# A change to a kernel

A Trainium2 kernel in Tile for eight cores. Each change is traced through the code before it is run; then its result is given, and at the end why.

## The inputs

From the reference program:

~~~python
kernel_name = 'mk_adaln_d1_jaxref_r4_58890e'
_drawn_inputs = setup_float32
def setup_float32(seed: int=0):
    np.random.seed(seed)
    _w = jnp.asarray
    def _L0_attn_setup():
        import jax, jax.numpy as jnp
        import numpy as np
        B, T, EMB, HEADS = (4, 512, 256, 16)
        CHUNK = EMB // HEADS
        key = jax.random.key(0)
        kx, kq, kk, kv, ku = jax.random.split(key, 5)
        s = CHUNK ** (-0.5)
        return {'x': jax.random.normal(kx, (B, T, EMB), jnp.float32), 'Wq': jax.random.normal(kq, (CHUNK, CHUNK), jnp.float32) * s, 'Wk': jax.random.normal(kk, (CHUNK, CHUNK), jnp.float32) * s, 'Wv': jax.random.normal(kv, (CHUNK, CHUNK), jnp.float32) * s, 'Wu': jax.random.normal(ku, (EMB, EMB), jnp.float32) * EMB ** (-0.5), 'bu': jnp.zeros((EMB,), jnp.float32)}
    _L0_attn_in = _L0_attn_setup()
    def _L0_ffn_setup():
        import jax, jax.numpy as jnp
        import numpy as np
        E = 16
        K = 4
        NG = 4
        TG = 2
        SCALE = 2.5
        NORM_TOPK = True
        H = 256
        I = 128
        SH_I = I * 2
        B, S = (2, 512)
        key = jax.random.key(0)
        ks = jax.random.split(key, 9)
        def w(k, shape, fan_in):
            return jax.random.normal(k, shape, jnp.float32) * (1.0 / np.sqrt(fan_in))
        return {'hidden_states': jax.random.normal(ks[0], (B, S, H), jnp.float32), 'gate_w': w(ks[1], (E, H), H), 'gate_bias': jnp.zeros((E,), jnp.float32), 'Wg': w(ks[2], (E, I, H), H), 'Wu': w(ks[3], (E, I, H), H), 'Wd': w(ks[4], (E, H, I), I), 'Ws_g': w(ks[5], (SH_I, H), H), 'Ws_u': w(ks[6], (SH_I, H), H), 'Ws_d': w(ks[7], (H, SH_I), SH_I)}
    _L0_ffn_in = _L0_ffn_setup()
    _L0_c = _w((lambda *s: np.random.randn(*s).astype(np.float32) * 0.05)(1, 256))
    _L0_wmod = _w((lambda *s: np.random.randn(*s).astype(np.float32) * 0.05)(256, 6 * 256) * 256 ** (-0.5))
    _d = {'L0_attn_x': _L0_attn_in['x'], 'L0_attn_Wq': _L0_attn_in['Wq'], 'L0_attn_Wk': _L0_attn_in['Wk'], 'L0_attn_Wv': _L0_attn_in['Wv'], 'L0_attn_Wu': _L0_attn_in['Wu'], 'L0_attn_bu': _L0_attn_in['bu'], 'L0_ffn_gate_w': _L0_ffn_in['gate_w'], 'L0_ffn_gate_bias': _L0_ffn_in['gate_bias'], 'L0_ffn_Wg': _L0_ffn_in['Wg'], 'L0_ffn_Wu': _L0_ffn_in['Wu'], 'L0_ffn_Wd': _L0_ffn_in['Wd'], 'L0_ffn_Ws_g': _L0_ffn_in['Ws_g'], 'L0_ffn_Ws_u': _L0_ffn_in['Ws_u'], 'L0_ffn_Ws_d': _L0_ffn_in['Ws_d'], 'L0_c': _L0_c, 'L0_wmod': _L0_wmod}
    _x0 = _d['L0_attn_x']
    _d['L0_attn_x'] = jax.random.normal(jax.random.fold_in(jax.random.key(0), 1), (1, 4096, 256), dtype=_x0.dtype)
    del _x0
    return _d
def setup_float32(seed=0):
    import zlib
    import numpy as np
    out = dict(_drawn_inputs(seed))
    spreads = {'L0_attn_bu': (0.0, 0.1), 'L0_ffn_gate_bias': (0.0, 0.1)}
    factors = {}
    for name, (base, spread) in spreads.items():
        noise = np.random.default_rng([zlib.crc32(name.encode()), seed]).standard_normal(out[name].shape)
        drawn = base * np.exp(spread * noise) if base else spread * noise
        out[name] = jnp.asarray(drawn.astype(out[name].dtype))
    for name, factor in factors.items():
        out[name] = (out[name] * factor).astype(out[name].dtype)
    return out
def setup_inputs():
    return {k: jnp.asarray(v).astype(jnp.bfloat16) for k, v in setup_float32(0).items()}
~~~

## The kernel

This version passes the check below. Parts that the changes do not touch are left out, as marked.

~~~python
from contextlib import ExitStack
import numpy as np
import ml_dtypes
from concourse import mybir, bass
from concourse.libnrt import (
    PhysicalAddress,
    get_dma_mask_from_physical,
    logical_to_physical_core_id,
)
ACT = mybir.ActivationFunctionType
ALU = mybir.AluOpType
AX = mybir.AxisListType
F32 = mybir.dt.float32
BF = mybir.dt.bfloat16
I32 = mybir.dt.int32
PE = mybir.EngineType.PE
POOL = mybir.EngineType.Pool
T, D, H, C = 4096, 256, 16, 16
NB = 32
NQ = 512
E = 16
I = 128
# ... lines 23 to 54 left out
def kernel(tc, ins, outs):
    nc = tc.nc
    V, S, G, P, SP = nc.vector, nc.scalar, nc.gpsimd, nc.tensor, nc.sync
# ... lines 58 to 64 left out
    with (
        tc.sbuf_pool(name="cst", bufs=1) as cst,
        tc.sbuf_pool(name="wk", bufs=2) as wk,
        tc.sbuf_pool(name="wst", bufs=24) as wst,
        tc.sbuf_pool(name="wks", bufs=3) as wks,
        tc.sbuf_pool(name="w1", bufs=1) as w1,
        tc.sbuf_pool(name="qpool", bufs=8) as qpool,
        tc.sbuf_pool(name="hpool", bufs=1) as hpool,
# ... lines 73 to 87 stand in the diff
                where[b] = (pi, j)
        region = ExitStack()
        region.enter_context(tc.manual_schedule(engines=ALL))
# ... lines 91 to 109 stand in the diff
            wqkv = cst.tile([16, 3, 16], BF, name="wqkv")
            for i, n in enumerate(["L0_attn_Wq", "L0_attn_Wk", "L0_attn_Wv"]):
                G.dma_start(out=wqkv[:, i, :], in_=ins[n][:, :])
            gbias = cst.tile([1, 16], BF, name="gbias")
# ... lines 114 to 143 stand in the diff
                    KT[pi] = ka[:, ko : ko + 512 * len(pc)].rearrange("p (b g t) -> p b g t", g=4, t=128)
                    ko += 512 * len(pc)
                else:
                    KT[pi] = cst.tile([128, len(pc), 4, 128], BF, name=f"K{pi}")[:]
            def fill_v(eng, pi):
                v32 = VP[pi][:].rearrange("p b h c -> p (b h c)").bitcast(I32).rearrange("p (b c) -> p b c", c=16)
# ... lines 150 to 159 stand in the diff
            ql = cst.tile([128, 2, 8, 32], BF, name="ql")
            G.memset(ql[:], 0.0)
            wqr = cst.tile([16, 8, 16], BF, name="wqr")
# ... lines 163 to 169 stand in the diff
                    return wst.tile([128, 8], F32, name="ln")[:, 0:n]
                R = {}
                d, v, sm_, w, y, yk, t = (nt() for _ in range(7))
                R["mean"], R["r"] = nt(), nt()
                fs = [
                    lambda: V.tensor_tensor(out=d, in0=st[:, :, 1], in1=st[:, :, 4], op=ALU.subtract),
                    lambda: V.tensor_tensor(out=v, in0=st[:, :, 2], in1=st[:, :, 5], op=ALU.add),
                    lambda: V.scalar_tensor_tensor(out=d, in0=d, scalar=64.0, in1=d, op0=ALU.mult, op1=ALU.mult),
                    lambda: V.tensor_tensor(out=sm_, in0=st[:, :, 1], in1=st[:, :, 4], op=ALU.add),
                    lambda: V.scalar_tensor_tensor(out=w, in0=d, scalar=256 * 1e-5, in1=v, op0=ALU.add, op1=ALU.add),
                    lambda: V.tensor_scalar(out=R["mean"], in0=sm_, scalar1=0.5, scalar2=None, op0=ALU.mult),
                    lambda: V.tensor_scalar(
                        out=y.bitcast(I32), in0=w.bitcast(I32), scalar1=-0.5, scalar2=1597463007.0, op0=ALU.mult, op1=ALU.add),
# ... lines 183 to 185 left out
                    lambda: V.scalar_tensor_tensor(out=t, in0=w, scalar=-4.2, in1=w, op0=ALU.add, op1=ALU.mult),
                    lambda: V.scalar_tensor_tensor(out=t, in0=t, scalar=7.0, in1=w, op0=ALU.add, op1=ALU.mult),
                    lambda: V.scalar_tensor_tensor(out=R["r"], in0=t, scalar=-7.0, in1=yk, op0=ALU.add, op1=ALU.mult),
                ]
                if want_nb:
                    R["nb"] = nt()
                    fs.append(lambda: V.scalar_tensor_tensor(
                        out=R["nb"], in0=sm_, scalar=-0.5, in1=R["r"], op0=ALU.mult, op1=ALU.mult))
                return fs, R
            def weave(main, fill, at):
                for i, f in enumerate(main):
                    f()
                    if i in at and fill:
                        fill.pop(0)()
                while fill:
                    fill.pop(0)()
            th = w1.tile([1, 256], F32, name="th")
            S.activation(out=th[:], in_=crow[:], func=ACT.Tanh, scale=0.5)
            sc_c = w1.tile([1, 256], F32, name="sc_c")
            scb = w1.tile([1, 256], BF, name="scb")
# ... lines 206 to 215 stand in the diff
            pre = pre_es.enter_context(tc.psum_pool(name="pre", bufs=1))
            ctp, amp, colp, mr0, mr1, mr2, misc, ztp = (pre.tile([128, 512], F32, name=f"pre{i}") for i in range(8))
            for k in range(2):
                P.matmul(ctp[:, k * 128 : (k + 1) * 128], lhsT=scb[:, k * 128 : (k + 1) * 128], rhs=one11[:], start=True, stop=True, skip_group_check=True)
            P.matmul(amp[:, 0:256], lhsT=wqr[:].rearrange("p h c -> p (h c)"), rhs=wkr[:, 0].rearrange("p h c -> p (h c)"), start=True, stop=True, skip_group_check=True)
            cT = cst.tile([128, 2, 128], BF, name="cT")
            S.copy(out=cT[:], in_=ctp[:, 0:256].rearrange("p (k m) -> p k m", k=2))
            for j in range(4):
                for k in range(2):
                    P.matmul(colp[:, j : j + 1], lhsT=wmod[:, k, 128 * j : 128 * j + 128], rhs=cT[:, k, 0:1], start=(k == 0), stop=(k == 1))
            for k in range(2):
                P.matmul(mr0[:], lhsT=cT[:, k, :], rhs=wmod[:, k, 0:512], start=(k == 0), stop=(k == 1))
            modr = cst.tile([128, 1536], F32, name="modr")
# ... lines 229 to 235 stand in the diff
                P.matmul(mr1[:], lhsT=cT[:, k, :], rhs=wmod[:, k, 512:1024], start=(k == 0), stop=(k == 1))
            for j in range(4):
                for k in range(2):
                    c0 = 768 + 128 * j
# ... lines 240 to 250 stand in the diff
                lambda: V.tensor_tensor(
                    out=bmA[:], in0=amp[:, 0:256].rearrange("p (h c) -> p h c", h=8)[:, :, 0:16],
                    in1=bm.rearrange("p (h c) -> p h c", h=8)[:, :, 0:16], op=ALU.mult),
                lambda: V.tensor_copy(out=mcol[:, 0:2], in_=colp[:, 0:2]),
                lambda: V.tensor_scalar(out=mcol[:, 2:4], in0=colp[:, 2:4], scalar1=1.0, scalar2=None, op0=ALU.add),
            ], (6, 9, 10))
            rq, mq = R0["r"], R0["mean"]
            zq = w1.tile([128, 4, D], BF, name="zq")
            def v_write(pi, j, r, mean):
                V.tensor_scalar(
                    out=VP[pi][:, j, :, 0:16], in0=xp[pi][j].rearrange("p (h c) -> p h c", h=16),
                    scalar1=mean, scalar2=r, op0=ALU.subtract, op1=ALU.mult)
            def k_dma(pi):
                SP.dma_start_transpose(
                    out=KT[pi].rearrange("p b g t -> p (b g) t"), in_=VP[pi][:].rearrange("p b h c -> p (b h c)"))
            zt = ztp[:].bitcast(BF)
            zqT = hpool.tile([128, 2, NQ], BF, name="hT")
            def zq_write(k):
                for t in range(4):
                    c = slice(k * 128, (k + 1) * 128)
                    V.tensor_scalar(out=zq[:, t, c], in0=xq[:, t, c], scalar1=mq[:, t : t + 1], scalar2=rq[:, t : t + 1], op0=ALU.subtract, op1=ALU.mult)
# ... lines 272 to 289 stand in the diff
            def q_mm(g, dst):
# ... lines 291 to 309 stand in the diff
                stt = wk.tile([128, 8, 6], F32, name="st_k")
                stats = [
                    (lambda c=c, pi=pi, j=j: V.bn_stats(out=stt[:, c, :], in_=xp[pi][j])) for c, (pi, j) in enumerate(cols)
# ... lines 313 to 315 left out
                for c, (pi, j) in enumerate(cols):
                    def f(c=c, pi=pi, j=j):
                        last = j == len(pieces[pi]) - 1
                        v_write(pi, j, R["r"][:, c : c + 1], R["mean"][:, c : c + 1])
                        if last:
                            k_dma(pi)
                            ready.add(pi)
                    writes.append(f)
                return stats, chain, writes
            def prep_all():
# ... lines 326 to 329 left out
                for bi in range(1, 6):
                    nxt = prep_lists(bi + 1) if bi < 5 else ([], [], [])
                    fill = list(nxt[0])
                    for i, f in enumerate(chain):
                        f()
                        if bi > 1 and i in (5, 6, 8, 9, 10, 11) and fill:
                            fill.pop(0)()
# ... lines 337 to 341 left out
                    while fill:
                        fill.pop(0)()
# ... lines 344 to 346 left out
                            f()
                            yield
                    stats, chain, writes = nxt
# ... lines 350 to 357 stand in the diff
            wgT = cst.tile([128, 2, 18, I], BF, name="wgT")
            wuT = cst.tile([128, 2, 18, I], BF, name="wuT")
            wdT = cst.tile([128, 18, D], BF, name="wdT")
            gwT = cst.tile([128, 2, 16], BF, name="gwT")
            def late_loads():
                G.dma_start(out=bu[:], in_=ins["L0_attn_bu"][None, :])
                G.dma_start(out=cw[:, 512:2560], in_=cb_d[:, 512:2560])
            def weight_transposes():
                SP.dma_start_transpose(out=wu_T[:], in_=ins["L0_attn_Wu"][:, :])
                SP.dma_start_transpose(out=gwT[:], in_=ins["L0_ffn_gate_w"][:, :])
                for n, sn, dst in (("Wg", "Ws_g", wgT), ("Wu", "Ws_u", wuT)):
                    SP.dma_start_transpose(
                        out=dst[:, :, 0:16, :].rearrange("p k e i -> p k (e i)"),
                        in_=ins["L0_ffn_" + n].rearrange("e i h -> (e i) h"))
                    SP.dma_start_transpose(
                        out=dst[:, :, 16:18, :].rearrange("p k e i -> p k (e i)"), in_=ins["L0_ffn_" + sn][:, :])
                SP.dma_start_transpose(
                    out=wdT[:, 0:16, :].rearrange("p e d -> p (e d)").unsqueeze(1), in_=ins["L0_ffn_Wd"].rearrange("e h i -> (e h) i"))
                SP.dma_start_transpose(out=wdT[:, 16:18, :], in_=ins["L0_ffn_Ws_d"][:, :])
            gaB = cst.tile([128, D], F32, name="gaB")
            gbB = cst.tile([128, D], F32, name="gbB")
            gbI = cst.tile([128, 2, D], BF, name="gbI")
            wuv = cst.tile([128, 4, D], BF, name="wuv")
            vl = w1.tile([128, 2, 256], BF, name="vl")
            oh = w1.tile([1, 128], BF, name="oh")
            def clampg(dst, src):
                ab = w1.tile([128, D], F32, name="cg")
                sg_ = w1.tile([128, D], F32, name="cs")
                V.tensor_scalar(out=ab[:], in0=src, scalar1=-1.0, scalar2=None, op0=ALU.mult)
                V.tensor_tensor(out=ab[:], in0=src, in1=ab[:], op=ALU.max)
                V.tensor_scalar(out=sg_[:], in0=src, scalar1=0.0, scalar2=2.0, op0=ALU.is_ge, op1=ALU.mult)
                V.tensor_scalar(out=sg_[:], in0=sg_[:], scalar1=-1.0, scalar2=None, op0=ALU.add)
                V.scalar_tensor_tensor(out=dst[:], in0=ab[:], scalar=0.25, in1=sg_[:], op0=ALU.max, op1=ALU.mult)
            def mod_cols():
                V.tensor_scalar(out=mcol[:, 6:8], in0=mcol[:, 6:8], scalar1=1.0, scalar2=None, op0=ALU.add)
# ... lines 393 to 395 left out
                V.tensor_tensor(
                    out=rvm[:], in0=rvr[:].rearrange("p (h c) -> p h c", h=8)[:, :, 0:16],
                    in1=bm.rearrange("p (h c) -> p h c", h=8)[:, :, 0:16], op=ALU.mult)
                V.memset(vl[:], 0.0)
                V.scalar_tensor_tensor(
                    out=vl[:].rearrange("p k (h c) -> p k h c", h=8)[:, :, :, 0:16],
                    in0=modr[:, 256:512].rearrange("p (k h c) -> p k h c", k=2, h=8), scalar=1.0,
                    in1=bc(rvm[:].unsqueeze(1), [128, 2, 8, 16]), op0=ALU.add, op1=ALU.mult)
                V.tensor_tensor(
                    out=ut[:],
                    in0=modr[:, 0:256].rearrange("p (k h c) -> p k h c", k=2, h=8),
                    in1=bc(rvm[:].unsqueeze(1), [128, 2, 8, 16]), op=ALU.mult)
                V.tensor_reduce(out=uc[:], in_=ut[:].rearrange("p k h c -> p k (h c)"), axis=AX.X, op=ALU.add)
                for k in range(2):
# ... lines 410 to 423 stand in the diff
                V.tensor_scalar(out=gbh[:], in0=gbiasB[:], scalar1=0.5, scalar2=None, op0=ALU.add)
                V.memset(tri[:], 0.0)
                for j in range(4):
# ... lines 427 to 431 left out
            flag = cst.tile([1, 1], I32, name="flag")
            flags = []
            def guard_max(g):
                V.tensor_reduce(out=qm[:, g : g + 1], in_=Q[g][:], axis=AX.X, op=ALU.max)
                V.tensor_reduce(out=qm[:, 4 + g : 5 + g], in_=Q[g][:], axis=AX.X, op=ALU.min)
            def guard_flag():
                qb = w1.tile([128, 8], BF, name="qb")
                V.tensor_scalar(out=qb[:, 0:4], in0=qm[:, 0:4], scalar1=Q_SAFE, scalar2=None, op0=ALU.is_gt)
                V.tensor_scalar(out=qb[:, 4:8], in0=qm[:, 4:8], scalar1=-Q_SAFE, scalar2=None, op0=ALU.is_lt)
                q1 = w1.tile([128, 1], F32, name="q1")
# ... lines 442 to 450 stand in the diff
                    skip_runtime_bounds_check_because="a comparison wrote 0 or 1, and only a branch reads it"))
            def gb_diag():
                router_consts()
                V.memset(gbI[:], 0.0)
                for k in range(2):
                    V.tensor_tensor(out=gbI[:, k, k * 128 : (k + 1) * 128], in0=ident, in1=gbB[:, k * 128 : (k + 1) * 128], op=ALU.mult)
            def fold_wd(j):
# ... lines 458 to 537 stand in the diff
                V.transpose(ot[:].rearrange("p a b -> p (a b)"), acc[:])
                rl = wk.tile([128, 16, 1], F32, name="rl")
                V.reciprocal(out=rl[:], in_=ot[:, :, 16:17])
                om = wk.tile([128, 16, 32], BF, name="om")
# ... lines 542 to 567 stand in the diff
            for ci in range(NCH):
# ... lines 569 to 583 stand in the diff
                    if next(prep, "end") == "end":
                        prepping = False
# ... lines 586 to 598 stand in the diff
                    finish_group(acc, On[ci // nch])
            psab_es.close()
            region.close()
        fin = [cst.tile([128, D], BF, name=f"fin{t}") for t in range(4)]
        def tail():
            S.activation(out=warm[:], in_=warm[:], func=ACT.Silu)
            ta_es = ExitStack()
            pta = ta_es.enter_context(tc.psum_pool(name="pta", bufs=1))
            x1 = cst.tile([128, 4, D], F32, name="x1")
            st2 = wk.tile([128, 8, 6], F32, name="st_k")
            ap_ = [pta.tile([128, 512], F32, name=f"ap{t}")[:, 0:256] for t in range(4)]
            for t in range(4):
                P.matmul(ap_[t], lhsT=ident, rhs=xq[:, t, :], start=True, stop=False)
                for g in range(3):
                    P.matmul(ap_[t], lhsT=On[g][:, t * 128 : (t + 1) * 128], rhs=wuv[:, g, :], start=False, stop=False)
            for t in range(4):
                P.matmul(ap_[t], lhsT=On[3][:, t * 128 : (t + 1) * 128], rhs=wuv[:, 3, :], start=False, stop=True)
                V.bn_stats(out=st2[:, t, :], in_=ap_[t])
# ... lines 617 to 619 left out
            hT = hpool.tile([128, 2, NQ], BF, name="hT")
            zt2 = [pta.tile([128, 1024], BF, name=f"zt{k}") for k in range(2)]
            z2 = []
            for t in range(4):
                z = cst.tile([128, D], BF, name=f"z2{t}")
                if t % 2 == 0:
                    V.tensor_scalar(out=z[:], in0=ap_[t], scalar1=R2["mean"][:, t : t + 1], scalar2=R2["r"][:, t : t + 1], op0=ALU.subtract, op1=ALU.mult)
                else:
                    S.activation(out=z[:], in_=ap_[t], func=ACT.Identity, scale=R2["r"][:, t : t + 1], bias=R2["nb"][:, t : t + 1])
                z2.append(z)
            for k in range(2):
                for t in (0, 2, 1, 3):
                    P.transpose(zt2[k][:, t * 128 : (t + 1) * 128], z2[t][:, k * 128 : (k + 1) * 128], ident)
            V.tensor_scalar(out=hT[:, 0, :], in0=zt2[0][:, 0:512], scalar1=mcol[:, 6:7], scalar2=mcol[:, 4:5], op0=ALU.mult, op1=ALU.add)
            S.activation(out=hT[:, 1, :], in_=zt2[1][:, 0:512], func=ACT.Identity, scale=mcol[:, 7:8], bias=mcol[:, 5:6])
            for t in range(4):
                S.copy(out=x1[:, t, :], in_=ap_[t])
            ta_es.close()
            tb_es = ExitStack()
            py = tb_es.enter_context(tc.psum_pool(name="py", bufs=1))
            ph = tb_es.enter_context(tc.psum_pool(name="ph", bufs=3))
            def hgu(e):
                hp = ph.tile([128, 2, 512], F32, name="hp")
                for j, w in enumerate((wgT, wuT)):
                    for k in range(2):
                        P.matmul(hp[:, j, :], lhsT=w[:, k, e, :], rhs=hT[:, k, :], start=(k == 0), stop=(k == 1))
                return hp
            def silu(hp):
                sl = wks.tile([128, NQ], BF, name="sl")
                S.activation(out=sl[:], in_=hp[:, 0, :], func=ACT.Silu)
                return sl
            lg = tile_v()
            for t in range(4):
                for k in range(2):
                    P.matmul(lg[:, t * 16 : t * 16 + 16], lhsT=hT[:, k, t * 128 : (t + 1) * 128], rhs=gwT[:, k, :], start=(k == 0), stop=(k == 1), skip_group_check=True)
            th4 = wk.tile([128, 4, 16], F32, name="th4")
            S.activation(out=th4[:], in_=lg[:, 0:64].rearrange("p (t e) -> p t e", t=4), func=ACT.Tanh, scale=0.5)
# ... lines 657 to 717 left out
            def down_h(yp, t, first):
                for k in range(2):
                    P.matmul(yp, lhsT=hT[:, k, t * 128 : (t + 1) * 128], rhs=gbI[:, k, :], start=(first and k == 0), stop=False, skip_group_check=True)
            def down(yp, t, e, a, last):
                P.matmul(yp, lhsT=a[:, t * 128 : (t + 1) * 128], rhs=wdT[:, e, :], start=False, stop=last, skip_group_check=True)
            def final(yp, t):
                V.tensor_tensor(out=fin[t][:], in0=yp, in1=x1[:, t, :], op=ALU.add)
            ats = tb_es.enter_context(tc.sbuf_pool(name="ats", bufs=1)).tile([128, 18, NQ], BF, name="ats")
            acts, cwf = [], {}
            pend = []
            def cw_pair(e):
                hp = ph.tile([128, 2, 512], F32, name="hp")
                for j in range(2):
                    P.matmul(hp[:, j, :], lhsT=sel[0:16, e + j, :], rhs=cwT[:], start=True, stop=True)
                cf = wk.tile([128, 2, NQ], BF, name="cwf")
                S.copy(out=cf[:], in_=hp[:])
                cwf[e], cwf[e + 1] = cf[:, 0, :], cf[:, 1, :]
            def act_of(e, hp, sl):
                i = len(acts)
                a = ats[:, i, :]
                if e < 16:
                    tt = wk.tile([128, NQ], BF, name="tt")
# ... lines 740 to 743 left out
                acts.append((e, a))
                pend.append((e, a))
            def down_step():
                for t in range(2):
                    down(yp01[t], t, *pend[0], False)
                pend.pop(0)
# ... lines 750 to 764 left out
            for i, (e, a) in enumerate(pend):
# ... lines 766 to 769 left out
            for t in range(2, 4):
                yp = ph.tile([128, 2, 512], F32, name="hp")[:, 0, 0:256]
                down_h(yp, t, True)
                for i, (e, a) in enumerate(acts):
                    down(yp, t, e, a, i == 17)
                final(yp, t)
            tb_es.close()
        with tc.If(flags[0] > 0, preferred_fallthrough_block=False) as cmp:
# ... lines 778 to 785 stand in the diff
                SP.dma_start(out=nmb, in_=nm_d[bass.ds(pid, 1)].rearrange("o p m -> (o p) m"))
                V.tensor_scalar(out=nmask, in0=nmb, scalar1=-1.0, scalar2=1e30, op0=ALU.add, op1=ALU.mult)
                for g in range(4):
                    for t in range(4):
                        neg = natp.tile([128, 128], BF, name="neg")
                        V.memset(neg[:], 0.0)
                        for hh in range(4):
                            mx = natp.tile([128, 8], F32, name="mx")
                            for i in range(2 * t + 2):
                                sn = psv.tile([128, 512], F32, name="pv")
                                for c in range(4):
                                    pi, jj = where[4 * i + c]
                                    P.matmul(
                                        sn[:, 128 * c : 128 * c + 128],
                                        lhsT=Q[g][32 * hh : 32 * hh + 17, 128 * t : 128 * t + 128],
                                        rhs=KT[pi][32 * hh : 32 * hh + 17, jj, g, :],
                                        start=True, stop=True, tile_position=(32 * hh, 0), skip_group_check=True)
                                if i < 2 * t:
                                    V.tensor_reduce(out=mx[:, i : i + 1], in_=sn[:], axis=AX.X, op=ALU.max)
                                else:
                                    sm_ = wk.tile([128, 16, 32], F32, name="ot")[:].rearrange("p a b -> p (a b)")
                                    j = i - 2 * t
                                    V.tensor_tensor(out=sm_, in0=sn[:], in1=nmask[:, 512 * j : 512 * j + 512], op=ALU.add)
# ... lines 809 to 811 left out
                            V.tensor_scalar(out=neg[:, 32 * hh + 16 : 32 * hh + 17], in0=m1[:], scalar1=-1.0, scalar2=None, op0=ALU.mult)
                        tp = psv.tile([128, 512], F32, name="pv")[:].bitcast(BF)
                        P.transpose(tp[:, 0:128], neg[:], ident)
                        V.tensor_tensor(out=Q[g][:, 128 * t : 128 * t + 128], in0=tp[:, 0:128], in1=Q[g][:, 128 * t : 128 * t + 128], op=ALU.add)
                    acc_ = tile_v()
                    for ci in range(g * nch, (g + 1) * nch):
                        emit_pv(ci, emit_exp(ci, emit_qk(ci), True), acc_)
# ... lines 819 to 825 left out
        with tc.collective(replica_groups=[list(range(8))], shared_outs=recv, sems=4) as cc:
            for arm in tc.SwitchCoreId([POOL]):
# ... lines 828 to 830 left out
                if rank == 0:
# ... lines 832 to 836 left out
                    for t in range(4):
                        G.tensor_copy(out=recv[t][:, 0, :], in_=fin[t][:])
                        cc.wait_inc(cc.sems[t], total, acquire=[recv[t]])
                else:
                    pa_ = PhysicalAddress.from_phys(dst, node_id=arm.node_id_4)
                    for t in range(4):
                        cc.remote_dma(
                            recv[t][:, rank, :], fin[t][:], remote_sem=cc.sems[t], pid=pa_.pnc, routing_id=pa_.rid,
# ... lines 845 to 848 left out
~~~

## The check

Each version is built for the chip and then run in the instruction-level simulator with its race detector on. The run must end, and the outputs must be finite and agree with the reference within bounds. A version can fail by a data race, a semaphore race, a deadlock, NaN or inf, wrong values, a read of memory that it has not written, or a refusal by the build. The simulator fills memory that was never written with NaN and refuses most reads of bytes that still belong to an earlier tile. Tile gives a tile its slot at its first write; tiles of one tag take their slots in the order in which the code first writes them, while other ready work may be reordered; a deadlock over slots is found when the kernel is built. The race detector takes semaphore waits and drains, with what follows from them, as order. Queue order serves between TensorE's matmuls and transposes, except in the row-tile case below; on another engine it does not order a compute instruction's write after an earlier compute instruction's read, whatever the distance. It also counts as data races, when nothing orders them, two engines on one PSUM bank and 32-partition quadrant, reads included; two matmuls from different row tiles of one tiling mode into one bank and quadrant; and two Pool instructions in which different Q7 cores both read or both write the same 16 partitions, the cores being counted from each operand's start partition. A wait on an engine's compute instruction covers its earlier compute instructions. Most reads of SBUF or PSUM bytes last written under another tensor's name are refused, padding included.

## Change 1, to the kernel above

~~~diff
--- before.py
+++ after.py
@@ -73,15 +73,15 @@
         tc.sbuf_pool(name="natp", bufs=1) as natp,
     ):
         ALL = {PE, POOL, mybir.EngineType.Activation, mybir.EngineType.DVE, mybir.EngineType.SP}
-        def tile_a():
-            return psa.tile([128, 4, 512], F32, name="scA")
-        def tile_b():
-            return psb.tile([128, 3, 512], F32, name="scB")
+        def tile_s(i):
+            return (psa, psb)[i % 2].tile([128, 3, 512], F32, name="scA" if i % 2 == 0 else "scB")
+        def tile_x():
+            return psx.tile([128, 512], F32, name="side")
         def tile_v():
             return psv.tile([128, 512], F32, name="pv")
-        pieces = [[0, 15, 16, 17], [12, 13, 14], [18, 19, 20], [9, 10, 11], [21, 22, 23], [6, 7, 8], [24, 25, 26],
+        pieces = [[0], [15, 16, 17], [12, 13, 14], [18, 19, 20], [9, 10, 11], [21, 22, 23], [6, 7, 8], [24, 25, 26],
                   [3, 4, 5], [27, 28, 29], [1, 2], [30, 31]]
-        batches = [[0], [1, 2], [3, 4], [5, 6], [7, 8], [9, 10]]
+        batches = [[0, 1], [2, 3], [4, 5], [6, 7], [8, 9], [10, 11]]
         where = {}
         for pi, pc in enumerate(pieces):
             for j, b in enumerate(pc):
@@ -91,19 +91,27 @@
         if True:
             xp = {}
             xall = cst.tile([128, 32, D], BF, name="XR")
-            def load_piece(pi):
+            def load_piece(eng, pi):
                 pc = pieces[pi]
-                if pi == 0:
-                    SP.dma_start(out=xall[:, 0, :], in_=x[0, 0:128, :])
-                    pc = pc[1:]
-                SP.dma_start(
+                eng.dma_start(
                     out=xall[:, pc[0] : pc[-1] + 1, :],
                     in_=x[0, pc[0] * 128 : (pc[-1] + 1) * 128, :].rearrange("(b p) d -> p b d", p=128),
                 )
                 xp[pi] = [xall[:, b, :] for b in pieces[pi]]
-            load_piece(0)
+            warm = cst.tile([1, 8], F32, name="warm")
+            V.memset(warm[:], 0.0)
+            load_piece(SP, 0)
             crow = cst.tile([1, 256], BF, name="crow")
             S.dma_start(out=crow[:], in_=ins["L0_c"][:, :])
+            load_piece(S, 1)
+            pid = SP.partition_id()
+            xq = cst.tile([128, 4, D], BF, name="xq")
+            SP.dma_start(
+                out=xq[:],
+                in_=x.rearrange("o (t p r) d -> (o r) p t d", r=8, p=128)[bass.ds(pid, 1)].rearrange(
+                    "o p t d -> (o p) t d"
+                ),
+            )
             wmod = cst.tile([128, 2, 1536], BF, name="wmod")
             wm = ins["L0_wmod"].rearrange("(k p) n -> p k n", p=128)
             S.dma_start(out=wmod[:, :, 0:512], in_=wm[:, :, 0:512])
@@ -114,30 +122,21 @@
             G.dma_start(out=gbias[:], in_=ins["L0_ffn_gate_bias"][None, :])
             cw = cst.tile([128, 512 + 2048], BF, name="cw")
             S.dma_start(out=cw[:, 0:512], in_=cb_d[:, 0:512])
-            S.dma_start(out=wmod[:, :, 512:1536], in_=wm[:, :, 512:1536])
             ident = cw[:, 0:128]
             bm = cw[:, 128:384]
             rep = cw[:, 384:512]
             sel = cw[:, 512:2560].rearrange("p (e m) -> p e m", e=16)
-            pid = SP.partition_id()
-            xq = cst.tile([128, 4, D], BF, name="xq")
-            SP.dma_start(
-                out=xq[:],
-                in_=x.rearrange("o (t p r) d -> (o r) p t d", r=8, p=128)[bass.ds(pid, 1)].rearrange(
-                    "o p t d -> (o p) t d"
-                ),
-            )
             SP.dma_start(out=wmod[:, :, 512:1536], in_=wm[:, :, 512:1536])
-            load_piece(1)
-            load_piece(2)
+            load_piece(SP, 2)
+            load_piece(SP, 3)
             mask = cst.tile([128, 16], BF, name="mask")
             SP.dma_start(out=mask[:], in_=mk_d[bass.ds(pid, 1)].rearrange("o p m -> (o p) m"))
-            for pi in range(3, 11):
-                load_piece(pi)
+            for pi in range(4, 12):
+                load_piece(SP, pi)
             VP, KT = {}, {}
             for pi, pc in enumerate(pieces):
                 VP[pi] = cst.tile([128, len(pc), 16, 32], BF, name=f"V{pi}")
-                if pi < 5:
+                if pi < 6:
                     if pi == 0:
                         ka = cst.tile([128, 8192], BF, name="KA")
                         ko = 0
@@ -150,10 +149,9 @@
                 eng.memset(v32[:, :, 8:9], 16256)
                 eng.memset(v32[:, :, 9:16], 0)
             fill_v(V, 0)
+            fill_v(V, 1)
             one11 = cst.tile([1, 128], BF, name="one11")
             V.memset(one11[:], 1.0)
-            warm = cst.tile([1, 8], F32, name="warm")
-            G.memset(warm[:], 0.0)
             S.activation(out=warm[:], in_=warm[:], func=ACT.Exp)
             wkr = cst.tile([16, 2, 8, 32], BF, name="wkr")
             G.memset(wkr[:], 0.0)
@@ -163,7 +161,7 @@
             G.tensor_copy(out=wqr[:], in_=bc(wqkv[:, 0, :].unsqueeze(1), [16, 8, 16]))
             G.tensor_scalar(out=wkr[:, 0, :, 0:16], in0=bc(wqkv[:, 1, :].unsqueeze(1), [16, 8, 16]), scalar1=1.0 / 16, scalar2=None, op0=ALU.mult)
             G.tensor_copy(out=wkr[:, 1, :, 0:16], in_=bc(wqkv[:, 2, :].unsqueeze(1), [16, 8, 16]))
-            for pi in (1, 2):
+            for pi in (2, 3):
                 fill_v(G, pi)
             def ln_chain(st, n, want_nb=False):
                 def nt():
@@ -206,10 +204,10 @@
             st = wk.tile([128, 8, 6], F32, name="st_k")
             V.bn_stats(out=st[:, 4, :], in_=xp[0][0])
             V.scalar_tensor_tensor(out=sc_c[:], in0=th[:], scalar=1.0, in1=crow[:], op0=ALU.add, op1=ALU.mult)
-            V.bn_stats(out=st[:, 5, :], in_=xp[0][1])
+            V.bn_stats(out=st[:, 5, :], in_=xp[1][0])
             V.tensor_scalar(out=scb[:], in0=sc_c[:], scalar1=0.5, scalar2=None, op0=ALU.mult)
             for j in range(2, 4):
-                V.bn_stats(out=st[:, 4 + j, :], in_=xp[0][j])
+                V.bn_stats(out=st[:, 4 + j, :], in_=xp[1][j - 1])
             for t in range(4):
                 V.bn_stats(out=st[:, t, :], in_=xq[:, t, :])
             pre_es = ExitStack()
@@ -229,7 +227,6 @@
             rvr = cst.tile([128, 256], F32, name="rvr")
             gbiasB = cst.tile([128, 16], F32, name="gbiasB")
             mcol = cst.tile([128, 8], F32, name="mcol")
-            S.copy(out=modr[:, 0:512], in_=mr0[:])
             P.matmul(misc[:, 0:256], lhsT=rep[0:16, :], rhs=wkr[:, 1].rearrange("p h c -> p (h c)"), start=True, stop=True)
             P.matmul(misc[:, 256:272], lhsT=one11[:], rhs=gbias[:], start=True, stop=True, skip_group_check=True)
             for k in range(2):
@@ -240,11 +237,6 @@
                     P.matmul(misc[:, 272 + j : 273 + j], lhsT=wmod[:, k, c0 : c0 + 128], rhs=cT[:, k, 0:1], start=(k == 0), stop=(k == 1), skip_group_check=True)
             for k in range(2):
                 P.matmul(mr2[:, 0:256], lhsT=cT[:, k, :], rhs=wmod[:, k, 1280:1536], start=(k == 0), stop=(k == 1), skip_group_check=True)
-            S.copy(out=modr[:, 512:1024], in_=mr1[:])
-            S.copy(out=mcol[:, 4:8], in_=misc[:, 272:276])
-            S.copy(out=rvr[:], in_=misc[:, 0:256])
-            S.copy(out=gbiasB[:], in_=misc[:, 256:272])
-            S.copy(out=modr[:, 1280:1536], in_=mr2[:, 0:256])
             bmA = cst.tile([128, 8, 16], BF, name="bmA")
             ch_, R0 = ln_chain(st, 8, want_nb=True)
             weave(ch_, [
@@ -272,18 +264,25 @@
             def zq_tr(k, zt):
                 for t in range(4):
                     P.transpose(zt[:, t * 128 : (t + 1) * 128], zq[:, t, k * 128 : (k + 1) * 128], ident)
+            v_write(0, 0, rq[:, 4:5], mq[:, 4:5])
+            k_dma(0)
+            for j in range(1, 3):
+                S.activation(
+                    out=VP[1][:, j, :, 0:16], in_=xp[1][j].rearrange("p (h c) -> p h c", h=16), func=ACT.Identity,
+                    scale=rq[:, 5 + j : 6 + j], bias=R0["nb"][:, 5 + j : 6 + j])
+            v_write(1, 0, rq[:, 5:6], mq[:, 5:6])
+            k_dma(1)
+            S.copy(out=modr[:, 0:512], in_=mr0[:])
+            S.copy(out=modr[:, 512:1024], in_=mr1[:])
+            S.copy(out=mcol[:, 4:8], in_=misc[:, 272:276])
+            S.copy(out=rvr[:], in_=misc[:, 0:256])
+            S.copy(out=gbiasB[:], in_=misc[:, 256:272])
+            S.copy(out=modr[:, 1280:1536], in_=mr2[:, 0:256])
             V.scalar_tensor_tensor(
                 out=ql[:, :, :, 0:16],
                 in0=mr0[:, 256:512].rearrange("p (k h c) -> p k h c", k=2, h=8), scalar=1.0,
                 in1=bc(bmA[:].unsqueeze(1), [128, 2, 8, 16]), op0=ALU.add, op1=ALU.mult)
             zq_write(0)
-            for j in range(2):
-                S.activation(
-                    out=VP[0][:, j, :, 0:16], in_=xp[0][j].rearrange("p (h c) -> p h c", h=16), func=ACT.Identity,
-                    scale=rq[:, 4 + j : 5 + j], bias=R0["nb"][:, 4 + j : 5 + j])
-            for j in range(2, 4):
-                v_write(0, j, rq[:, 4 + j : 5 + j], mq[:, 4 + j : 5 + j])
-            k_dma(0)
             zq_tr(0, zt)
             V.tensor_scalar(out=zqT[:, 0, :], in0=zt[:, 0:512], scalar1=mcol[:, 2:3], scalar2=mcol[:, 0:1], op0=ALU.mult, op1=ALU.add)
             Q = [qpool.tile([128, NQ], BF, name="Q") for _ in range(4)]
@@ -291,19 +290,16 @@
                 P.matmul(dst, lhsT=ql[:, g // 2].rearrange("p h c -> p (h c)")[:, (g % 2) * 128 : (g % 2) * 128 + 128], rhs=zqT[:, g // 2, :], start=True, stop=True)
             qp0 = pre.tile([128, 512], F32, name="pre0")
             q_mm(0, qp0[:])
-            qp1 = pre.tile([128, 512], F32, name="pre1")
-            q_mm(1, qp1[:])
             S.copy(out=Q[0][:], in_=qp0[:])
-            S.copy(out=Q[1][:], in_=qp1[:])
             pre_es.close()
             att_es = ExitStack()
             psv = att_es.enter_context(tc.psum_pool(name="psv", bufs=1))
             psab_es = ExitStack()
-            ppa = psab_es.enter_context(tc.sbuf_pool(name="ppa", bufs=3))
-            ppb = psab_es.enter_context(tc.sbuf_pool(name="ppb", bufs=2))
+            ppt = psab_es.enter_context(tc.sbuf_pool(name="ppt", bufs=6))
             psa = psab_es.enter_context(tc.psum_pool(name="psa", bufs=1))
             psb = psab_es.enter_context(tc.psum_pool(name="psb", bufs=1))
-            ready = {0}
+            psx = psab_es.enter_context(tc.psum_pool(name="psx", bufs=1))
+            ready = {0, 1}
             def prep_lists(bi):
                 cols = [(pi, j) for pi in batches[bi] for j in range(len(pieces[pi]))]
                 n = len(cols)
@@ -350,8 +346,7 @@
             prep = prep_all()
             while next(prep) != "first":
                 pass
-            zq_write(1)
-            for pi in range(3, 11):
+            for pi in range(4, 12):
                 fill_v(G, pi)
             wu_T = cst.tile([128, 2, D], BF, name="wu_T")
             bu = cst.tile([1, D], BF, name="bu")
@@ -410,14 +405,20 @@
                     V.tensor_copy(out=vl[:, k, 16:17], in_=uc[:, k : k + 1])
                 V.memset(oh[:], 0.0)
                 V.memset(oh[:, 16:17], 1.0)
-            def fold_wuv(gs):
-                pm = tile_b()
-                for i, g in enumerate(gs):
-                    P.matmul(pm[:, i, 0:256], lhsT=vl[:, g // 2, (g % 2) * 128 : (g % 2) * 128 + 128], rhs=wu_T[:, g // 2, :], start=True, stop=(g != 0))
-                    if g == 0:
-                        P.matmul(pm[:, i, 0:256], lhsT=oh[:], rhs=bu[:], start=False, stop=True)
-                for i, g in enumerate(gs):
-                    V.tensor_tensor(out=wuv[:, g, :], in0=pm[:, i, 0:256], in1=gaB[:], op=ALU.mult)
+            def fold_wuv(g):
+                pm = tile_x()
+                P.matmul(pm[:, 0:256], lhsT=vl[:, g // 2, (g % 2) * 128 : (g % 2) * 128 + 128], rhs=wu_T[:, g // 2, :], start=True, stop=(g != 0))
+                if g == 0:
+                    P.matmul(pm[:, 0:256], lhsT=oh[:], rhs=bu[:], start=False, stop=True)
+                V.tensor_tensor(out=wuv[:, g, :], in0=pm[:, 0:256], in1=gaB[:], op=ALU.mult)
+            def q_late(g):
+                pm = tile_x()
+                q_mm(g, pm[:])
+                V.tensor_copy(out=Q[g][:], in_=pm[:])
+            def zq_late():
+                pm = tile_x()[:].bitcast(BF)
+                zq_tr(1, pm)
+                V.tensor_scalar(out=zqT[:, 1, :], in0=pm[:, 0:512], scalar1=mcol[:, 3:4], scalar2=mcol[:, 1:2], op0=ALU.mult, op1=ALU.add)
             tri = cst.tile([128, 2, 4, 4], F32, name="tri")
             gbh = cst.tile([128, 16], F32, name="gbh")
             def router_consts():
@@ -442,9 +443,9 @@
                 V.tensor_reduce(out=q1[:], in_=qb[:], axis=AX.X, op=ALU.add)
                 q2 = w1.tile([128, 1], BF, name="q2")
                 V.tensor_copy(out=q2[:], in_=q1[:])
-                pm = tile_b()
-                P.matmul(pm[0:1, 0, 0:1], lhsT=q2[:], rhs=q2[:], start=True, stop=True)
-                V.tensor_scalar(out=flag[:], in0=pm[0:1, 0, 0:1], scalar1=0.5, scalar2=None, op0=ALU.is_gt)
+                pm = tile_x()
+                P.matmul(pm[0:1, 0:1], lhsT=q2[:], rhs=q2[:], start=True, stop=True)
+                V.tensor_scalar(out=flag[:], in0=pm[0:1, 0:1], scalar1=0.5, scalar2=None, op0=ALU.is_gt)
             def guard_load():
                 flags.append(nc.values_load(
                     flag[0:1, 0:1], min_val=0, max_val=1,
@@ -458,80 +459,57 @@
                 V.tensor_tensor(
                     out=wdT[:, 2 * j : 2 * j + 2, :], in0=wdT[:, 2 * j : 2 * j + 2, :],
                     in1=bc(gbB[:].unsqueeze(1), [128, 2, D]), op=ALU.mult)
-            slots = [[0]] + [[b, 32 - b] for b in range(15, 0, -1)]
-            seq = [(s, hh) for s in slots for hh in range(4)]
-            gch = []
-            i = 0
-            gch.append(("A", seq[0:4]))
-            gch.append(("B", seq[4:7]))
-            gch.append(("A", [([16], hh) for hh in range(4)]))
-            i = 7
-            for _ in range(8):
-                gch.append(("B", seq[i : i + 3]))
-                gch.append(("A", seq[i + 3 : i + 7]))
-                i += 7
-            gch.append(("B", seq[63:64]))
-            chunks = [(g, kind, ch) for g in range(4) for kind, ch in gch]
+            def width(bk):
+                return NQ - 16 * bk
+            slots = [[0]] + [[bk, 32 - bk] for bk in range(15, 0, -1)]
+            banks = [[(0, s[0], hh)] + [(width(s[0]), bk, hh) for bk in s[1:]] for s in slots for hh in range(4)]
+            banks += [[(0, 16, hh), (256, 16, hh + 1)] for hh in (0, 2)]
+            gch = [banks[i : i + 3] for i in range(0, 66, 3)]
+            chunks = [(g, ch) for g in range(4) for ch in gch]
             nch = len(gch)
+            def units(ch):
+                return [(j, *bk[u]) for u in range(2) for j, bk in enumerate(ch) if u < len(bk)]
             def emit_qk(ci):
-                g, kind, ch = chunks[ci]
-                sc = tile_a() if kind == "A" else tile_b()
-                for u in range(2):
-                    for j, (s, hh) in enumerate(ch):
-                        if u >= len(s):
-                            continue
-                        off = sum(NQ - 16 * b for b in s[:u])
-                        b = s[u]
-                        nb_ = NQ - 16 * b
-                        pi, jj = where[b]
-                        P.matmul(
-                            sc[:, j, off : off + nb_],
-                            lhsT=KT[pi][32 * hh : 32 * hh + 17, jj, g, :],
-                            rhs=Q[g][32 * hh : 32 * hh + 17, 16 * b : NQ],
-                            start=True, stop=True, tile_position=(32 * hh, 0), skip_group_check=True,
-                        )
+                g, ch = chunks[ci]
+                sc = tile_s(ci)
+                for j, off, bk, hh in units(ch):
+                    pi, jj = where[bk]
+                    P.matmul(
+                        sc[:, j, off : off + width(bk)],
+                        lhsT=KT[pi][32 * hh : 32 * hh + 17, jj, g, :],
+                        rhs=Q[g][32 * hh : 32 * hh + 17, 16 * bk : NQ],
+                        start=True, stop=True, tile_position=(32 * hh, 0), skip_group_check=True,
+                    )
                 return sc
             def emit_exp(ci, sc, shifted=False):
-                g, kind, ch = chunks[ci]
-                n = len(ch)
-                w = sum(NQ - 16 * b for b in ch[0][0])
-                pt = ppa.tile([128, 4, 512], BF, name="ptA") if kind == "A" else ppb.tile([128, 3, 512], BF, name="ptB")
-                S.activation(out=pt[:, 0:n, 0:w], in_=sc[:, 0:n, 0:w], func=ACT.Exp)
-                def mul_mask(ap, n):
+                g, ch = chunks[ci]
+                pt = ppt.tile([128, 3, 512], BF, name="pt")
+                S.activation(out=pt[:], in_=sc[:], func=ACT.Exp)
+                us = [(off, j) for j, off, _, _ in units(ch)]
+                while us:
+                    off, j0 = us.pop(0)
+                    n = 1
+                    while us and us[0] == (off, j0 + n):
+                        us.pop(0)
+                        n += 1
+                    ap = pt[:, j0 : j0 + n, off : off + 16]
                     mk = bc(mask[:].unsqueeze(1), [128, n, 16])
                     if shifted:
                         V.scalar_tensor_tensor(out=ap, in0=ap, scalar=3e38, in1=mk, op0=ALU.min, op1=ALU.mult)
                     else:
                         G.tensor_tensor(out=ap, in0=ap, in1=mk, op=ALU.mult)
-                mul_mask(pt[:, 0:n, 0:16], n)
-                js = 0
-                while js < n:
-                    s = ch[js][0]
-                    je = js
-                    while je < n and ch[je][0] is s:
-                        je += 1
-                    if len(s) > 1:
-                        o = NQ - 16 * s[0]
-                        mul_mask(pt[:, js:je, o : o + 16], je - js)
-                    js = je
                 return pt
             def emit_pv(ci, pt, acc):
-                g, kind, ch = chunks[ci]
+                g, ch = chunks[ci]
                 last = ci % nch == nch - 1
-                for u in range(2):
-                    for j, (s, hh) in enumerate(ch):
-                        if u >= len(s):
-                            continue
-                        off = sum(NQ - 16 * b for b in s[:u])
-                        b = s[u]
-                        nb_ = NQ - 16 * b
-                        pi, jj = where[b]
-                        P.matmul(
-                            acc[32 * hh : 32 * hh + 32, 16 * b : NQ],
-                            lhsT=VP[pi][:, jj, 4 * g + hh, :],
-                            rhs=pt[:, j, off : off + nb_],
-                            start=(b == 0), stop=last, tile_position=(0, 32 * hh), skip_group_check=True,
-                        )
+                for j, off, bk, hh in units(ch):
+                    pi, jj = where[bk]
+                    P.matmul(
+                        acc[32 * hh : 32 * hh + 32, 16 * bk : NQ],
+                        lhsT=VP[pi][:, jj, 4 * g + hh, :],
+                        rhs=pt[:, j, off : off + width(bk)],
+                        start=(bk == 0), stop=last, tile_position=(0, 32 * hh), skip_group_check=True,
+                    )
             On = [qpool.tile([128, NQ], BF, name="Q") for _ in range(4)]
             def finish_group(acc, on):
                 ot = wk.tile([128, 16, 32], F32, name="ot")
@@ -542,26 +520,35 @@
                 V.tensor_tensor(out=om[:], in0=ot[:], in1=bc(rl[:], [128, 16, 32]), op=ALU.mult)
                 V.transpose(on[:], om[:].rearrange("p a b -> p (a b)"))
             NCH = len(chunks)
-            side = {4: [late_loads], nch + 1: [lambda: clampg(gaB, modr[:, 512:768])], nch + 3: [mod_cols],
-                    nch + 6: [lambda: fold_wuv([0])], nch + 8: [lambda: fold_wuv([1])],
-                    nch + 10: [lambda: fold_wuv([2])], nch + 12: [lambda: fold_wuv([3])],
-                    nch + 15: [lambda: clampg(gbB, modr[:, 1280:1536])], 2 * nch + 1: [gb_diag]}
+            side = {}
+            def at(ci, f):
+                side.setdefault(ci, []).append(f)
+            at(4, late_loads)
+            at(16, lambda: q_late(1))
+            at(nch + 1, lambda: clampg(gaB, modr[:, 512:768]))
+            at(nch + 2, mod_cols)
+            at(nch + 3, lambda: zq_write(1))
+            at(nch + 4, zq_late)
+            at(nch + 5, lambda: q_late(2))
+            at(nch + 6, lambda: q_late(3))
+            for g in range(4):
+                at(nch + 7 + g, lambda g=g: fold_wuv(g))
+                at(nch + 12 + g, lambda g=g: guard_max(g))
+            at(nch + 17, lambda: clampg(gbB, modr[:, 1280:1536]))
+            at(2 * nch + 1, gb_diag)
+            at(2 * nch + 2, guard_flag)
+            at(2 * nch + 5, guard_load)
             for j in range(9):
-                side[2 * nch + 3 + 2 * j] = [lambda j=j: fold_wd(j)]
+                at(2 * nch + 4 + j, lambda j=j: fold_wd(j))
             def alloc_recv():
                 rv_ = cst.tile([128, 32, D], BF, name="XR")
                 recv.extend(rv_[:, 8 * t : 8 * t + 8, :] for t in range(4))
             def clear_recv(t):
                 V.memset(recv[t].rearrange("p r d -> p (r d)").bitcast(F32), 0.0)
             recv = []
-            for g in range(4):
-                side.setdefault(nch + 14 + g, []).append(lambda g=g: guard_max(g))
-            side.setdefault(3 * nch + 10, []).append(guard_flag)
-            side.setdefault(3 * nch + 14, []).append(guard_load)
-            assert 3 * nch not in side
-            side[3 * nch] = [alloc_recv]
-            for t in range(4):
-                side[3 * nch + 2 + 2 * t] = [lambda t=t: clear_recv(t)]
+            at(3 * nch, alloc_recv)
+            for t in range(4):
+                at(3 * nch + 2 + 2 * t, lambda t=t: clear_recv(t))
             scs = {0: emit_qk(0), 1: emit_qk(1)}
             acc = None
             prepping = True
@@ -569,15 +556,9 @@
                 if ci % nch == 0:
                     acc = tile_v()
                 pt = emit_exp(ci, scs.pop(ci))
-                if ci == 2:
-                    S.activation(out=zqT[:, 1, :], in_=qp[:, 0, :].bitcast(BF)[:, 0:512], func=ACT.Identity, scale=mcol[:, 3:4], bias=mcol[:, 1:2])
-                    for g in (2, 3):
-                        q_mm(g, qp[:, g - 1, :])
-                    for g in (2, 3):
-                        S.copy(out=Q[g][:], in_=qp[:, g - 1, :])
                 n_ = 0
                 while prepping:
-                    need = {where[b][0] for c in chunks[ci : ci + 5] for s_, _ in c[2] for b in s_}
+                    need = {where[u[2]][0] for c in chunks[ci : ci + 5] for u in units(c[1])}
                     if n_ >= 4 and need <= ready:
                         break
                     n_ += 1
@@ -586,13 +567,7 @@
                         weight_transposes()
                 for f in side.get(ci, []):
                     f()
-                if ci == 1:
-                    qp = tile_b()
-                    zq_tr(1, qp[:, 0, :].bitcast(BF))
-                elif ci == 2:
-                    scs[3] = emit_qk(3)
-                    scs[4] = emit_qk(4)
-                elif ci + 2 < NCH:
+                if ci + 2 < NCH:
                     scs[ci + 2] = emit_qk(ci + 2)
                 emit_pv(ci, pt, acc)
                 if ci % nch == nch - 1:
@@ -778,8 +753,7 @@
             with (
                 tc.psum_pool(name="psa2", bufs=1) as psa,
                 tc.psum_pool(name="psb2", bufs=1) as psb,
-                tc.sbuf_pool(name="ppa2", bufs=3) as ppa,
-                tc.sbuf_pool(name="ppb2", bufs=2) as ppb,
+                tc.sbuf_pool(name="ppt2", bufs=6) as ppt,
             ):
                 nmask = cst.tile([128, 1536], F32, name="modr")[:, 0:1024]
                 nmb = cst.tile([128, 2, 1536], BF, name="wmod")[:, 0, 0:1024]
~~~

### Trace

1. The hunks, in order.
 - Tiles: `tile_a`/`tile_b` become `tile_s(i)`, three banks alternating between psa and psb, plus `tile_x` ("side", one bank, psx). Pieces become 12 and batches pair up 0..11.
 - Loads: `load_piece` takes an engine. `warm`, `pid` and `xq` move up, and the S copy of the second `wmod` load goes.
 - KA holds `pi < 6`. `fill_v` ranges shift, and bn_stats reads `xp[0][0]` and `xp[1][0..2]`.
 - The S copies from `mr0`, `mr1`, `misc` and `mr2` move after the first K transposes.
 - Q[1] leaves the prologue. Pools ppa/ppb become ppt (6 bufs) and psx is added. `zq_write(1)` leaves the place after the prep start.
 - `fold_wuv(g)`, `q_late`, `zq_late` and `guard_flag` use the side bank.
 - Chunks become uniform groups of three banks, with `units`. `emit_qk`, `emit_exp` and `emit_pv` are rewritten.
 - The side schedule is re-timed, the special cases at ci 1 and 2 go, and the fallback uses ppt2.

2. PSUM total in the attention region: psv 1, psa 3, psb 3, psx 1, so 8 banks of 8. The `pre` pool (8 tiles) ends at `pre_es.close()` before these open. In the fallback, psa2 3 + psb2 3 + psv 1 = 7, and the closures of `tile_s` and `emit_exp` read the rebound psa, psb and ppt. These fit.

3. SBUF: the old ppa/ppb took 3·4096 + 2·3072 = 18432 bytes per partition. ppt takes 6·3072 = 18432. Equal.

4. Pieces and K. KA has 8192 columns; pieces 0 to 5 have 1+3·5 = 16 blocks of 512, which is 8192 exactly. `fill_v` covers 0 and 1 on V, 2 and 3 on G, then 4 to 11 on G, so all twelve are filled.

5. Statistics columns. `st[:, 4]` is block 0 and `st[:, 5]` is block 15. For j = 2, 3, `st[:, 4 + j]` takes `xp[1][j - 1]`, so columns 6 and 7 are blocks 16 and 17. The activation uses `rq[:, 5 + j : 6 + j]` for j = 1, 2, which is columns 6 and 7, and `v_write(1, 0, rq[:, 5:6]...)` takes column 5. They match, and `nb` exists because `want_nb=True`.

6. Does every chunk fill what `S.activation(out=pt[:], in_=sc[:]...)` reads? Slot [0] has width 512. For [bk, 32-bk] the widths are 512-16bk and 16bk, together 512. The added banks hold two units of block 16, width 256 each, at 0 and 256. The bank count is 64 + 2 = 66, so `gch` has 22 chunks of three full banks. No unwritten column is read.

7. Is K ready in time? Chunk 0 is block 0 for hh 0..2. Chunk 1 is block 0 for hh 3 and [15,17] for hh 0 and 1. Both need only pieces 0 and 1, which are `ready` before the loop. At ci = 0, `need` spans chunks 0 to 4, and prep runs until those pieces are ready before `emit_qk(2)` is emitted.

8. Late Q. `q_late(1)` sits at ci 16, and the first use is `emit_qk(22)` at ci 20. `zq_write(1)` is at 25, `zq_late` at 26, `q_late(2)` and `q_late(3)` at 27 and 28, while chunk 44 is emitted at ci 42. `guard_max` starts at 34, after all Q are written. The tag "Q" has eight slots for eight tiles (Q and On), so On[0] written at ci 21 before Q[2] needs no release.

9. The side bank. Each use is a PE write followed by one V read before the next tile takes the slot. No later PE instruction is needed to free it, so no circular wait appears.

10. Mask grouping. In the last chunk of a group (ci % 22 = 21), `units` gives offset 0 for j = 0, 1, 2, then (j 0, 496), (j 1, 256), (j 2, 256). The runs are three, one and two banks, and each `ap` is 16 columns wide at the right offset. Pool reads and writes the same partitions with the same cores, so the mask multiply is sound.

11. Row tiles in `emit_qk`. Each matmul uses `tile_position=(32 * hh, 0)` and 17 rows, with 128 output partitions, so hh selects the row tile and every output covers all four quadrants of bank j. For a bank from `slots`, both units carry the same hh, so one bank has one row tile.

12. Does that hold for the added banks? `banks += [[(0, 16, hh), (256, 16, hh + 1)] for hh in (0, 2)]` puts hh 0 and 1 in one bank, and hh 2 and 3 in the next. By hand for ci = 21: the banks are 63 ([1,31], hh 3), 64 (hh 0, 1) and 65 (hh 2, 3). The matmul order is j0 row 96, j1 row 0 into columns 0:256, j2 row 64 into 0:256, j0 row 96, j1 row 32 into 256:512, j2 row 96 into 256:512. Bank j = 1 is thus written from row tiles 0 and 32, and bank j = 2 from 64 and 96.

13. Does anything order the pair? No engine reads `sc` between the two writes; the exp comes after all six. Both are TensorE instructions, so Tile gives queue order alone. On PSUM the Trainium skill states that different row tiles may not access one bank at the same time, that software must synchronise them, and that two such writes into one bank × quadrant raise the collision. Disjoint columns do not help, since the unit is bank × quadrant. The old code had `("A", [([16], hh) for hh in range(4)])`, one bank per hh, so this pairing is new.

14. Could intervening instructions separate them? Between the j1 writes stand only the row-64 and row-96 matmuls on other banks, which carry no wait on the row-0 one. The pair stays unordered.

15. Remaining places: in `emit_pv` the tiles are `(0, 32 * hh)`, column tiles on distinct quadrants with full 128 rows, so no row-tile issue there. The moved S copies against V's read of `mr0` touch one bank from two engines within one tensor, and Tile serialises that.

16. Weighing: spaces, indices, readiness and Q order close. The forecast is a PSUM race in the 22nd chunk of the first head group, where row tiles 0 and 32 both write one scores bank without a wait. It needs no particular input and recurs in every group.

Verdict before the run: it fails with a data race (chance of passing: 4 in 100).

### Result

The version failed with a data race.

~~~text
concourse.bass_interp.WorkerRaceCondition: Worker process crashed during simulation: 1 (exit code 1), 2 (exit code 1), 3 (exit code 1), 4 (exit code 1), 5 (exit code 1), 6 (exit code 1), 7 (exit code 1), 8 (exit code 1)
Worker 1 raised bass_rust.PsumBankConflict: PSUM bank conflict (core 0): PE WRITE(scB_898) and the earlier PE WRITE(scB_898) both use PSUM bank 5, partitions 0-31, and nothing orders them: the earlier instruction is PE instruction #534 and engine PE is only synchronized with PE instructions through #494. PSUM collision: two Tensor Engine matmuls from different row tiles (stationary operands at SBUF partitions 0 and 32, tiling mode 32x128) write the same PSUM bank quadrant (partitions 0-127 and 0-127) without ordering. The PE array runs different row tiles of one tiling mode concurrently; on tr [cut]
Prior Instruction I-900 :  PE Matmult out=[dt.float32@scB_898_set+512:[[1536, 128], [1, 256]]] in=[dt.bfloat16@Q_303_set+256:[[512, 17], [1, 256]], dt.bfloat16@KA_155_set+1024:[[8192, 17], [1, 128]]] start_tensor_calc=True stop_tensor_calc=True tile_size=(32, 128) tile_position=(0, 0) ldweights=False  layer=timed_kernel
Current Instruction I-903 :  PE Matmult out=[dt.float32@scB_898_set+768:[[1536, 128], [1, 256]]] in=[dt.bfloat16@Q_303_set+16640:[[512, 17], [1, 256]], dt.bfloat16@KA_155_set+263168:[[8192, 17], [1, 128]]] start_tensor_calc=True stop_tensor_calc=True tile_size=(32, 128) tile_position=(32, 0) ldweights=False  layer=timed_kernel
Prior Instruction Traceback:
File "kernel.py", line 571, in kernel
scs[ci + 2] = emit_qk(ci + 2)
File "kernel.py", line 477, in emit_qk
P.matmul(
~~~

## Trying a fix

Step 12, with step 13, found this: I-900 (row tile 0, `scB_898` offset 512) and I-903 (row tile 32, offset 768) are bank j = 1's two halves, PSUM bank 5. The added `banks +=` line pairs them. Each bank needs one `hh`, with `exp` limited to written columns.

~~~diff
--- before.py
+++ after.py
@@ -464,6 +464,6 @@
             slots = [[0]] + [[bk, 32 - bk] for bk in range(15, 0, -1)]
             banks = [[(0, s[0], hh)] + [(width(s[0]), bk, hh) for bk in s[1:]] for s in slots for hh in range(4)]
-            banks += [[(0, 16, hh), (256, 16, hh + 1)] for hh in (0, 2)]
-            gch = [banks[i : i + 3] for i in range(0, 66, 3)]
+            banks += [[(0, 16, hh)] for hh in range(4)]
+            gch = [banks[i : i + 3] for i in range(0, len(banks), 3)]
             chunks = [(g, ch) for g in range(4) for ch in gch]
             nch = len(gch)
@@ -485,5 +485,9 @@
                 g, ch = chunks[ci]
                 pt = ppt.tile([128, 3, 512], BF, name="pt")
-                S.activation(out=pt[:], in_=sc[:], func=ACT.Exp)
+                n, nf, wh = len(ch), sum(bk[0][1] != 16 for bk in ch), width(16)
+                if nf:
+                    S.activation(out=pt[:, 0:nf, :], in_=sc[:, 0:nf, :], func=ACT.Exp)
+                if nf < n:
+                    S.activation(out=pt[:, nf:n, 0:wh], in_=sc[:, nf:n, 0:wh], func=ACT.Exp)
                 us = [(off, j) for j, off, _, _ in units(ch)]
                 while us:
~~~

Every scores bank now has one row tile. A group has 68 banks in 23 chunks; the last two hold one full and two half banks, then two half banks. The exp reads only written columns, and masks and products follow `units`. Side work moves with `nch`: Q[1] is written at 16, needed at 21. Pools stay equal. The last chunk sets `stop` for two heads only, but the passing kernel did so for one. A second hidden fault is the main risk. Chance of passing: 80 in 100.

The patched version passed the check.

The run confirms that one head per bank removes the conflict. The patched version was not run on a chip. The patch is a cure: no two row tiles share a scores bank, and no wait was added. It gives up the 22 uniform full chunks: a group has 23, 92 in all, and its mixed chunk needs two activations. The same line mends the j = 2 pair. The split `exp` was not tested alone.

## Why change 1 failed

The rule that decides the case is that two matmuls from different row tiles of one tiling mode may not write one PSUM bank and quadrant unordered, at whatever columns. It is in the message and on the Trainium skill's PSUM page, which measured error 1004 for such pairs at 4 or more fp32 columns per matmul. These write 256, so a chip is likely harmed (not run). Before the change, one bank per head protected these lines.

The trace in hindsight. Steps 11 to 13 decided it, and they hold: step 12's hand-run order gives the pair in ci = 21, and step 13 saw queue order alone. The operands agree: Q offset 256 is block 16, and 16640 = 32·512 + 256 is the same block at row 32. psv, psa and psb stack as banks 0, 1–3 and 4–6, so j = 1 of scB is bank 5. The failing run left the j = 2 pair (rows 64 and 96) and the later groups unreported; the same line made them, and the patched version passed without them.

To carry over. When units are repacked into shared PSUM banks, list the row tile of every matmul writing each bank and quadrant. Within one bank and quadrant, neither disjoint columns nor queue order separates different row tiles of one tiling mode; another bank, another quadrant or a real order such as a wait between the two writes does.
